# A change to a kernel

A Trainium2 kernel in raw Bass. Each change is traced through the code before it is run; then its result is given, and at the end why.

## The inputs

From the reference program:

~~~python
kernel_name = 'mk_prb_d4_jaxref_r8_e63c30'
~~~

The reference program's inputs, by name, type and shape:

~~~text
L0_attn_x: float32 [4, 1024, 128]
L0_attn_W: float32 [128, 128]
L0_attn_bias: float32 [128]
L0_ffn_W_r: float32 [128, 128]
L0_ffn_W_k: float32 [128, 128]
L0_ffn_W_v: float32 [128, 128]
L0_ffn_mu_r: float32 [128]
L0_ffn_mu_k: float32 [128]
L1_attn_qkv: float32 [128, 3, 16, 64]
L1_attn_out_w: float32 [16, 64, 128]
L1_attn_rpe_bias: float32 [16, 256]
L1_ffn_gate_w: float32 [128, 8]
L1_ffn_gate_b: float32 [8]
L1_ffn_w1: float32 [8, 128, 512]
L1_ffn_b1: float32 [8, 512]
L1_ffn_w2: float32 [8, 512, 128]
L1_ffn_b2: float32 [8, 128]
L1_ffn_ln_g: float32 [128]
L1_ffn_ln_b: float32 [128]
L2_attn_Wq: float32 [128, 128]
L2_attn_Wk: float32 [128, 128]
L2_attn_Wv: float32 [128, 128]
L2_attn_Wo: float32 [128, 128]
L2_ffn_router_w: float32 [128, 8]
L2_ffn_router_b: float32 [8]
L2_ffn_w1: float32 [8, 128, 512]
L2_ffn_b1: float32 [8, 512]
L2_ffn_w2: float32 [8, 512, 128]
L2_ffn_b2: float32 [8, 128]
L2_ffn_ow1: float32 [128, 512]
L2_ffn_ob1: float32 [512]
L2_ffn_ow2: float32 [512, 128]
L2_ffn_ob2: float32 [128]
L3_attn_conv_w: float32 [128, 1, 3]
L3_attn_maa_x: float32 [128]
L3_attn_maa_w: float32 [128]
L3_attn_maa_k: float32 [128]
L3_attn_maa_v: float32 [128]
L3_attn_maa_r: float32 [128]
L3_attn_maa_g: float32 [128]
L3_attn_maa_w1: float32 [128, 160]
L3_attn_maa_w2: float32 [5, 32, 128]
L3_attn_time_decay: float32 [128]
L3_attn_decay_w1: float32 [128, 64]
L3_attn_decay_w2: float32 [64, 128]
L3_attn_Wr: float32 [128, 128]
L3_attn_Wk: float32 [128, 128]
L3_attn_Wv: float32 [128, 128]
L3_attn_Wg: float32 [128, 128]
L3_attn_Wo: float32 [128, 128]
L3_attn_ln_w: float32 [128]
L3_attn_ln_b: float32 [128]
L3_attn_gate_w: float32 [128, 128]
L3_attn_gate_b: float32 [128]
L3_ffn_W_r: float32 [128, 128]
L3_ffn_W_k: float32 [128, 128]
L3_ffn_W_v: float32 [128, 128]
L3_ffn_mu_r: float32 [128]
L3_ffn_mu_k: float32 [128]
~~~

## The kernel

This version passes the check below. Parts that the changes do not touch are left out, as marked.

~~~python
import concourse.bass as bass
from concourse import mybir
from contextlib import ExitStack
import numpy as np
F32 = mybir.dt.float32
BF16 = mybir.dt.bfloat16
U32 = mybir.dt.uint32
I32 = mybir.dt.int32
ALU = mybir.AluOpType
ACT = mybir.ActivationFunctionType
AX = mybir.AxisListType
P = 128
B, T = 4, 1024
N = B * T
NT = N // P
TT = T // P
CH = 512
CT = CH // P
# ... lines 19 to 23 left out
    def sb(self, name, shape, dt=F32):
        return self.ctx.enter_context(self.nc.sbuf_tensor(f"{self.tag}_{name}", shape, dt))
    def ps(self, name, shape=(P, CH), dt=F32):
        return self.ctx.enter_context(self.nc.psum_tensor(f"{self.tag}_{name}", list(shape), dt))
    def sem(self, name):
        s = self.nc.alloc_semaphore(f"{self.tag}_{name}")
        self.sems.append(s)
        return s
    def end(self):
        self.nc.clear_and_free_semaphores(self.sems)
        self.nc.all_engine_barrier()
        self.ctx.close()
def load_columns(sp, sem, dst, src, lo=0, hi=None):
# ... lines 37 to 41 left out
def constants(nc, G, wts, first, small, tab, late):
    ph = Phase(nc, "init")
# ... lines 44 to 46 left out
    H, S = 16, 256
    qstack, kstack = tab["qstack"], tab["kstack"]
# ... lines 49 to 55 left out
        def _(sp):
            lo, n = rpe
            sp.dma_start(G["WA"][0:H, lo:lo + n + 1], wts[0][0:H, lo:lo + n + 1]).then_inc(small_in, 16)
            sp.dma_start(G["X"][:, :, :], G["x_dram"].rearrange("(n p) d -> p n d", p=P)).then_inc(loaded, 16)
            n = 16 + load_columns(sp, loaded, G["WA"], wts[0], 0, first)
            sp.wait_ge(loaded, n)
# ... lines 62 to 106 left out
def layernorm(nc, G, tag, loads=None):
    ph = Phase(nc, tag)
    X, XNT = G["X"], G["XNT"]
    stats = ph.sb("stats", [P, NT, 6])
    mean, half, sq, m2, var, sd, rstd = (ph.sb(n, [P, NT]) for n in ("mean", "half", "sq", "m2", "var", "sd", "rstd"))
    XR = G["XR"]
    H = NT // 2
    NB = 4
# ... lines 115 to 122 left out
            def _(sp):
                loads(sp)
# ... lines 125 to 163 left out
        def _(act):
            def deviation(h):
                cut = slice(h * H, (h + 1) * H)
                act.wait_ge(mv_done, h + 1)
                act.activation(sd[:, cut], var[:, cut], ACT.Sqrt, bias=G["eps"][:, 0:1], scale=0.25).then_inc(sd_done, 1)
            deviation(0)
            for c in range(NT // CT):
                b, h = divmod(c, TT // CT)
                if c == H // CT:
                    deviation(1)
                act.wait_ge(tr_done, c + 1)
                act.copy(XNT[:, b, 1 + h * CH:1 + (h + 1) * CH], pst[c % NB][:, :]).then_inc(out_done, 1)
        @block.tensor
        def _(pe):
            for c in range(NT // CT):
                pe.wait_ge(xn_dve, c + 1)
                if c >= NB:
                    pe.wait_ge(out_done, c - NB + 1)
                for k in range(CT):
                    ins = pe.transpose(pst[c % NB][:, k * P:(k + 1) * P], XR[:, c * CT + k, :], G["ident"][:, :])
                ins.then_inc(tr_done, 1)
    ph.end()
def channel_mix(nc, G, tag, wr, wk, wv, mu_r, mu_k, attn=None):
    ph = Phase(nc, tag)
    X, XNT = G["X"], G["XNT"]
# ... lines 189 to 200 left out
        ph.sem(n) for n in names)
    def tokens(c, by):
        return XNT[:, c // 2, by + c % 2 * CH:by + (c % 2 + 1) * CH]
    with nc.Block() as block:
        @block.vector
        def _(dve):
            def mix(c):
# ... lines 208 to 227 left out
            def add(c):
                dve.wait_ge(tr_done, c + 1)
                rows = X[:, c * CT:(c + 1) * CT, :]
                dve.tensor_tensor(rows, rows, pst[c % NV][:, :].rearrange("p (k d) -> p k d", k=CT), ALU.add).then_inc(x_done, 1)
# ... lines 232 to 246 left out
        def _(act):
            for c in range(NC):
                s = c % 2
                act.wait_ge(rk_done, c + 1)
                act.activation(kr[:, s, :], psk[s][:, :], ACT.Relu).then_inc(relu_done, 1)
                if c >= 2:
                    act.wait_ge(v_done, c - 1)
                act.wait_ge(relu_done, c + 1)
                act.activation(k2[:, s, :], kr[:, s, :], ACT.Square).then_inc(k2_done, 1)
                if c >= 2:
                    act.wait_ge(delta_done, c - 1)
                act.activation(sig[:, s, :], psr[s][:, :], ACT.Sigmoid).then_inc(sig_done, 1)
        @block.tensor
        def _(pe):
# ... lines 261 to 278 left out
            def turn(c):
                s = c % 2
                pe.wait_ge(delta_done, c + 1)
                if c >= NV:
                    pe.wait_ge(x_done, c - NV + 1)
                for k in range(CT):
                    ins = pe.transpose(pst[c % NV][:, k * P:(k + 1) * P], delta[:, s, k * P:(k + 1) * P], G["ident"][:, :])
                ins.then_inc(tr_done, 1)
# ... lines 287 to 300 left out
def attention(nc, G, tag, wq_all, wk_all, wv_all, wo_all, tab, scale, w1, w2, trips, sp_extra, pool_extra, join=None):
    ph = Phase(nc, tag)
    X, XNT = G["X"], G["XNT"]
    XR = G["XR"][:, :, :].rearrange("p n d -> p (n d)")
    HG = 2
    D = P // HG
    QH = P // 2
    first_trip, end_trip = trips
    NG = 2 * (end_trip - first_trip)
    IT = NG * B
# ... lines 311 to 313 left out
    R = C * HG
    K = P - 1
    UNIT = (TT + 1) * P
    NB = 4
    ROUNDS = 3
    TILES = ((0, 1, 6, 7), (2, 3, 4, 5))
    wq, wk, wv, wo = ph.sb("wq", [P, P]), ph.sb("wk", [P, P]), ph.sb("wv", [P, P]), ph.sb("wo", [P, P])
# ... lines 321 to 332 left out
    pS = [ph.ps(f"S{i}") for i in range(NB)]
    pT = [ph.ps(f"T{h}") for h in range(2)]
    pO = ph.ps("O")
    pP = ph.ps("P")
# ... lines 337 to 339 left out
    s_ps, s_sb, p_sb, r_inv, n_sb = (ph.sem(n) for n in ("sps", "ssb", "psb", "rinvs", "nsb"))
    t_ps, t_sb_a, t_sb_d, pv_ps, o_sb, y_ps, x_sb = (
        ph.sem(n) for n in ("tps", "tsba", "tsbd", "pvps", "osb", "yps", "xsb"))
# ... lines 343 to 349 left out
        lo, hi = keys(step % E, c)
        at = base(step % E, c)
# ... lines 352 to 355 left out
    def turned(step, u, c):
        lo, hi = keys(step % E, c)
        front, rest = turned_units[step % 2][u]
        at = base(step % E, c) - CH
# ... lines 360 to 368 left out
        at = 0
# ... lines 370 to 376 left out
    with nc.Block() as block:
# ... lines 378 to 433 left out
        def _(pe):
# ... lines 435 to 447 left out
            def output(p, j):
                if p < 0:
                    return
                if p % B == 0 and j == 0:
                    pe.wait_ge(wo_ok, p // B + 1)
                pe.wait_ge(o_sb, p * 2 + j + 2)
                for t, i in enumerate(TILES[j]):
                    ins = pe.matmul(pP[:, t * P:(t + 1) * P], mU[p % 2][:, i * P:(i + 1) * P], wo[:, :], start=True, stop=True)
                ins.then_inc(y_ps, 1)
# ... lines 457 to 471 left out
            def turn(step, r):
# ... lines 473 to 476 left out
                for u, c in turn_parts(r):
                    v = soft(step, u, c)
                    for j in range(v.shape[1] // P):
                        for h in range(2):
                            rows = slice(h * QH, (h + 1) * QH)
                            ins = pe.transpose(pT[h][:, at:at + QH], v[rows, j * P:(j + 1) * P], G["ident"][rows, rows])
                        at += QH
                ins.then_inc(t_ps, 1)
            def values(step):
# ... lines 486 to 490 left out
                if e % 2 == 0:
                    pe.wait_ge(o_sb, p * 2 + e // 2 + 1)
# ... lines 493 to 577 left out
        def _(act):
# ... lines 579 to 584 left out
            def project_k(p, half):
# ... lines 586 to 588 left out
                act.copy(Kf[:, p % 2, half * CH:(half + 1) * CH], pP[:, :]).then_inc(k_sb, 1)
# ... lines 590 to 597 left out
            def copy(step, r):
                act.wait_ge(t_ps, step * ROUNDS + r + 1)
                for dst, src in halves(step, r, 0):
                    ins = act.copy(dst, src)
                ins.then_inc(t_sb_a, 1)
            def empty(p, h):
                act.wait_ge(pv_ps, p * E + 2 * h + 2)
                act.copy(groups(mU[p % 2].rearrange("p (g t) -> p g t", g=4), h), pO[:, :].rearrange("p (g t) -> p g t", g=2))\
                   .then_inc(o_sb, 1)
            act.sem_inc(t_sb_a, 1)
            act.sem_inc(o_sb, 1)
# ... lines 609 to 640 left out
        def _(dve):
# ... lines 642 to 646 left out
            def bias(step, c, u):
# ... lines 648 to 653 left out
                L = (tile_of(e, c) + 1) * P
                lo, hi = keys(e, c)
                first, end = L - 1 - lo, L - hi - 1
# ... lines 657 to 666 left out
            def copy(step, r):
                dve.wait_ge(t_ps, step * ROUNDS + r + 1)
                for dst, src in halves(step, r, 1):
                    ins = dve.tensor_copy(dst, src)
                ins.then_inc(t_sb_d, 1)
            def inverse(step, part):
# ... lines 673 to 676 left out
                dve.reciprocal(rinv[:, e, part, :], rsum[:, e, part, :]).then_inc(r_inv, 1)
            def add(p, j, hook):
                if p < 0:
                    return
                if join:
                    join["settled"](dve, hook)
                dve.wait_ge(y_ps, p * 2 + j + 1)
                b = p % B
                xv = groups(X[:, b * TT:(b + 1) * TT, :].rearrange("p (g k) d -> p g (k d)", g=4), j)
                dve.tensor_tensor(xv, xv, pP[:, :].rearrange("p (g t) -> p g t", g=2), ALU.add).then_inc(x_sb, 1)
            dve.sem_inc(s_sb, NB)
            dve.sem_inc(t_sb_d, 1)
# ... lines 689 to 699 left out
            for it in range(IT):
                for e in range(E):
                    step = it * E + e
                    copy(step, 0)
                    for u in range(HG):
                        bias(step + 2, 0, u)
                    copy(step, 1)
# ... lines 707 to 709 left out
                    copy(step, 2)
# ... lines 711 to 721 left out
                        for hook in (2 * step, 2 * step + 1):
                            join["vector"](dve, hook, x_sb, max(0, 2 * (it - 1) + max(0, e - 1)))
# ... lines 724 to 730 stand in the diff
    HW = HU // 2
    SR = qstack.shape[1]
# ... lines 733 to 739 stand in the diff
    units, masks = ph.sb("units", [P, 2 * P], BF16), ph.sb("masks", [P, 3, P], BF16)
    maskq, masked = ph.sb("maskq", [P, CH]), ph.sb("masked", [P, 2, CH])
    zeros = w2[:, 0:CH]
    NP = 4
    PT = [w1[:, s * 2 * CH:(s + 1) * 2 * CH].rearrange("p (v t) -> p v t", v=2) for s in range(NP)]
    mx = ph.sb("mx", [P, NS, 2, HW, TT])
    mx2 = ph.sb("mx2", [P, NS, 2, HW, CT])
    ROWS = HU * TT
# ... lines 748 to 753 stand in the diff
    pE = [ph.ps(f"E{i}", (P, 2, CH)) for i in range(2)]
    pO = ph.ps("O")
    sunits = [[(3, 0)], [(1, 0)], [(2, 0), (0, 0)], [(4, 0)], [(5, 0)], [(6, 0)], [(7, 0)], [(5, 1)], [(6, 1), (4, 1)], [(7, 1)]]
    eunits = [[(0, 0)], [(0, 1), (0, 3)], [(0, 2)], [(1, 0)], [(1, 1)], [(1, 2)], [(1, 3)], [(1, 4)], [(1, 5), (1, 7)], [(1, 6)]]
    STEPS = len(sunits)
# ... lines 759 to 764 stand in the diff
    zeroed, consts, cleared = ph.sem("zeroed"), ph.sem("consts"), ph.sem("cleared")
# ... lines 766 to 772 stand in the diff
    def keys(k):
        at = 0
# ... lines 775 to 779 left out
        at = 0
# ... lines 781 to 784 left out
    def width(k):
        return sum(n for _, _, _, n in queries(k))
# ... lines 787 to 792 stand in the diff
    for k in range(LEAD):
        for u in range(HU):
            take("s", 1, k, u)
        if k == 1:
            take("m", 0)
    for it in range(IT):
        for n in range(STEPS):
            if ahead(it, n):
                for u in range(HU):
                    take("s", *ahead(it, n), u)
            if n == OUT1 and it:
                take("o", it - 1, 1)
            if n == MAXIMA and it + 1 < IT:
# ... lines 806 to 812 stand in the diff
            pool.memset(zeros, 0.0).then_inc(zeroed, 1)
            pool.memset(maskq[:, :], 0.0).then_inc(consts, 1)
# ... lines 815 to 819 left out
            pool.affine_select(out=masks[:, :, :], in_=masks[:, :, :], compare_op=ALU.is_ge, fill=-3.0e38,
                               base=-HP, pattern=[[HP, 3], [1, P]], channel_multiplier=-1).then_inc(consts, 1)
# ... lines 822 to 828 stand in the diff
                pool.wait_ge(m_part, it * 3 + 2)
                pool.tensor_copy(mrow[:, 1, :], res).then_inc(m_part, 1)
                pool.wait_ge(m_part, it * 3 + 3)
                pool.tensor_tensor(mrow[:, 2, :], res, mrow[:, 1, :], ALU.subtract).then_inc(m_row, 1)
                if it == 0:
                    pool.wait_ge(R["stored"], 16 * R["stores"])
# ... lines 835 to 841 stand in the diff
                s, h = it % NS, it * HU
                for half in range(2):
                    for dst, src in ((QS, qstack), (KS, kstack)):
# ... lines 845 to 847 left out
            def maxima(it):
                s = it % NS
                for a in range(3):
# ... lines 851 to 854 left out
                    for half in range(2):
                        r = 64 * half + MR + a
                        sp.dma_start(QS[s][r:r + 1, :, :].rearrange("o w (t q) -> o (w t) q", t=TT),
                                     mrow[half * HW * TT:(half + 1) * HW * TT, a, :]).then_inc(mrow_in[s], 16)
# ... lines 859 to 861 left out
            for it in range(IT - 1):
                maxima(it + 1)
                if it + NS < IT:
                    sp.wait_ge(e_ps, (it + 1) * EQ)
# ... lines 866 to 871 left out
        def _(pe):
            def first(it, k, pair):
# ... lines 874 to 876 left out
                at = ring["s", it, k, 2 * pair]
                parts = list(keys(k))
# ... lines 879 to 892 stand in the diff
                s = it % NS
                if q == 0:
                    pe.wait_ge(mrow_in[s], (it // NS + 1) * ROW_IN)
                pe.wait_ge(e_sb, it * EQ + q + 1)
                for c, j, lo, n in queries(q // 2):
# ... lines 898 to 901 left out
                    if diag:
                        for k in range(2):
                            for half in range(2):
                                rows, m = slice(half * HP, (half + 1) * HP), 1 + half - k
                                ins = pe.matmul(pE[q % 2][:, half, lo:lo + (k + 1) * HP], units[rows, m * HP:m * HP + P],
                                                masks[rows, m, 0:(k + 1) * HP], start=False, stop=k == 1)
                ins.then_inc(e_ps, 1)
            def weigh(it, k):
                c = eunits[k][0][0]
                if k in (0, EMPTIED[0]) and it + c:
                    pe.wait_ge(o_sb, 2 * it + c)
                pe.wait_ge(e_sb, it * EQ + 2 * k + 4)
                for c, j, lo, n in queries(k):
                    for u in range(HU):
                        ins = pe.matmul(pO[32 * u:32 * u + 9, CH - n:CH], V9[:, it, u, j, :], PT[(2 * k + u // 2) % NP][:, u % 2, lo:lo + n],
                                        start=(j == 0), stop=(k + 1 in EMPTIED))
                ins.then_inc(weighed, 1)
# ... lines 919 to 927 stand in the diff
            pe.wait_ge(consts, 6)
            for k in range(STEPS):
# ... lines 930 to 936 left out
            for it in range(IT):
                for n in range(STEPS):
# ... lines 939 to 946 left out
                    elif it:
                        weigh(it - 1, STEPS - 1)
                    if n == OUT1 and it:
                        turn_out(it - 1, 1)
                    if n == MAXIMA and it + 1 < IT:
# ... lines 952 to 959 stand in the diff
                w = width(q // 2)
                act.wait_ge(e_ps, it * EQ + q + 1)
                act.activation(PT[q % NP][:, :, 0:w], pE[q % 2][:, :, 0:w], ACT.Exp).then_inc(e_sb, 1)
            def empty(it, c):
                act.wait_ge(weighed, it * STEPS + EMPTIED[c])
# ... lines 965 to 970 stand in the diff
                for n in range(STEPS):
                    if n == 1 and it:
                        empty(it - 1, 1)
# ... lines 974 to 981 stand in the diff
                s = it % NS
# ... lines 983 to 997 stand in the diff
            def rows(it):
                at = ring["m", it]
                dve.wait_ge(ring_in, at + 1)
                if it:
                    dve.wait_ge(m_row, it)
                dve.tensor_scalar(minus, pS[at % SB][0:ROWS, 0:P], -1.0, None, ALU.mult).then_inc(ring_out, 1)
            def normalise(it, c):
                at = ring["o", it, c]
                v = pS[at % SB][:, :].rearrange("p (t u d) -> p t u d", t=CT, u=HU)
# ... lines 1007 to 1015 stand in the diff
            for k in range(LEAD):
                maximum(1, k)
                if k == 1:
                    rows(0)
            for it in range(IT):
                for n in range(STEPS):
                    if ahead(it, n):
                        maximum(*ahead(it, n))
                    if n == OUT1 and it:
                        normalise(it - 1, 1)
                    if n == MAXIMA and it + 1 < IT:
# ... lines 1027 to 1089 stand in the diff
    XNT, XR = G["XNT"], G["XR"]
    E, W, TL = 8, R["width"], R["tiles"]
# ... lines 1092 to 1107 left out
    pL, pC, pD, pE = (ph.ps(n) for n in ("L", "C", "D", "E"))
    const, own, bias_sb, bias_ps, lg_ps, both_sb, cnt_ps, dif_sb, ex_sb = (
        ph.sem(n) for n in ("const", "own", "biassb", "biasps", "lgps", "bothsb", "cntps", "difsb", "exsb"))
    ends_sb, ends_ps, past_sb, eid_ps, rows_out = (
        ph.sem(n) for n in ("endssb", "endsps", "pastsb", "eidps", "rowsout"))
    flat = "p n e -> p (n e)"
    with nc.Block() as block:
        @block.sync
        def _(sp):
            sp.dma_start(R["rows"].rearrange("(n p) d -> p n d", p=P), XR[:, :, :]).then_inc(rows_out, 16)
            sp.wait_ge(const, 1)
            for k in range(TL // 8):
                sp.dma_start(R["slots"][k * 8 * P:(k + 1) * 8 * P, :].rearrange("(p n) d -> p (n d)", p=P), zrows[:, :])\
                  .then_inc(rows_out, 16)
            sp.wait_ge(rows_out, 16 * (1 + TL // 8))
        @block.gpsimd
        def _(pool):
            pool.memset(zrows[:, :], 0.0).then_inc(const, 1)
            pool.iota(io[:, :, :], [[0, NT], [1, E]], base=0, channel_multiplier=0,
                      allow_small_or_imprecise_dtypes=True).then_inc(const, 1)
            pool.iota(steps[:, :, :], [[0, E], [P, NT]], base=0, channel_multiplier=0,
                      allow_small_or_imprecise_dtypes=True).then_inc(const, 1)
            pool.iota(tile_io[:, :], [[1, TL]], base=0, channel_multiplier=0,
                      allow_small_or_imprecise_dtypes=True).then_inc(const, 1)
            pool.memset(zero[:, :], 0.0).then_inc(const, 1)
            pool.memset(part[:, :], 1.0 / P).then_inc(const, 1)
# ... lines 1134 to 1152 left out
        def _(act):
            act.wait_ge(dif_sb, 1)
            act.activation(ex[:, :], dif[:, :], ACT.Exp).then_inc(ex_sb, 1)
        @block.vector
        def _(dve):
# ... lines 1158 to 1162 left out
            dve.tensor_scalar(dg[:, :], G["ident"][0:E, 0:E], gb, None, ALU.mult).then_inc(bias_sb, 1)
# ... lines 1164 to 1216 left out
def moe_tiles(nc, G, w12, b2, R):
    ph = Phase(nc, "f1t")
# ... lines 1219 to 1230 left out
    pY = [ph.ps(f"Y{i}", (P, P)) for i in range(2)]
    BL = TL // 8
    rows_in = [ph.sem(f"rowsin{k}") for k in range(BL)]
    rows_out = [ph.sem(f"rowsout{k}") for k in range(2)]
    w_ok, b_ok, x_ps, x_sb, up, gelu, down, sum_sb, y_sb, spread_ps, spread_sb = (
        ph.sem(n) for n in ("wok", "bok", "xps", "xsb", "up", "gelu", "down", "sumsb", "ysb", "spreadps", "spreadsb"))
    with nc.Block() as block:
        @block.sync
        def _(sp):
            for n in range(3):
                sp.wait_ge(R["sent"][n], 16 * len(range(n, 2 * NT, 3)))
            for k in range(BL):
                sp.dma_start(xs[:, k * 8:(k + 1) * 8, :], slots[k * 8 * P:(k + 1) * 8 * P, :].rearrange("(t p) d -> p t d", p=P))\
                  .then_inc(rows_in[k], 16)
            for k in range(BL):
                sp.wait_ge(y_sb, (k + 1) * 8)
                sp.dma_start(outs[k * 8 * P:(k + 1) * 8 * P, :].rearrange("(t p) d -> p t d", p=P), ys[:, k % 2, :, :])\
                  .then_inc(rows_out[k % 2], 16)
            for k in range(2):
                sp.wait_ge(rows_out[k], 16 * len(range(k, BL, 2)))
        @block.gpsimd
        def _(pool):
            for t in range(TL):
                e = pool.value_load(eid[0:1, t:t + 1], min_val=0, max_val=7)
                if t >= NW:
                    pool.wait_ge(down, t - NW + 1)
                pool.tensor_copy(wb[:, t % NW, :], w12[:, bass.ds(e * EW, EW)]).then_inc(w_ok, 1)
                if t == 0:
                    pool.wait_ge(spread_sb, 2)
                if t >= NW:
                    pool.wait_ge(sum_sb, t - NW + 1)
                pool.tensor_copy(bias[:, t % NW, :], spread[:, bass.ds(e * P, P)]).then_inc(b_ok, 1)
        @block.tensor
        def _(pe):
            def turn(t):
                if t % 8 == 0:
                    pe.wait_ge(rows_in[t // 8], 16)
                if t >= 2:
                    pe.wait_ge(x_sb, t - 1)
                pe.transpose(pX[t % 2][:, :], xs[:, t, 0:P], G["ident"][:, :]).then_inc(x_ps, 1)
# ... lines 1271 to 1303 left out
        def _(act):
            for half in range(2):
                act.wait_ge(spread_ps, half + 1)
                act.copy(spread[:, half * CH:(half + 1) * CH], pU[half][:, :]).then_inc(spread_sb, 1)
            for t in range(TL):
                if t >= 2:
                    act.wait_ge(down, t - 1)
                act.wait_ge(up, t + 1)
                for f in range(FC):
                    act.activation(h[:, t % 2, f, :], pU[t % 2][:, f * P:(f + 1) * P], ACT.Gelu,
                                   bias=wb[:, t % NW, FC * P + f:FC * P + f + 1]).then_inc(gelu, 1)
        @block.vector
        def _(dve):
# ... lines 1317 to 1321 left out
            def outputs(t):
# ... lines 1323 to 1328 left out
                dve.tensor_tensor(y, pY[t % 2][:, :], bias[:, t % NW, :], ALU.add).then_inc(sum_sb, 1)
                dve.wait_ge(sum_sb, t + 1)
                dve.tensor_scalar(y, y, xs[:, t, P:P + 1], None, ALU.mult).then_inc(y_sb, 1)
# ... lines 1332 to 1338 left out
def routing(nc, G, layer):
    W, TL = P + 1, 2 * NT + 8
    def sb(name, shape, dt):
        return layer.enter_context(nc.sbuf_tensor("f1" + name, shape, dt))
    R = dict(width=W, tiles=TL, slot=sb("slot", [P, 2, NT], U32), eid=sb("eid", [1, TL], I32), sel=sb("sel", [8, TL], F32))
    R["ring"] = G["WA"][:, 0:3 * W].rearrange("p (n w) -> p n w", n=3)
    R["share"] = G["WA"][:, 3 * W:3 * W + 2 * NT].rearrange("p (c n) -> p c n", c=2)
    R["rows"] = nc.dram_tensor("f1_rows", [N, P], F32).ap()
    R["slots"] = nc.dram_tensor("f1_slots", [TL * P, W], F32).ap()
    R["outs"] = nc.dram_tensor("f1_outs", [TL * P, P], F32).ap()
    R["marked"], R["gathered"], R["joined"] = (nc.alloc_semaphore("f1_" + n) for n in ("marked", "gathered", "joined"))
    R["ring_in"] = [nc.alloc_semaphore(f"f1_ringin{n}") for n in range(3)]
    R["sent"] = [nc.alloc_semaphore(f"f1_sent{n}") for n in range(3)]
    return R
def dispatch(R):
    ring, ring_in, sent = R["ring"], R["ring_in"], R["sent"]
# ... lines 1355 to 1367 left out
def collect(G, R, wts, join):
# ... lines 1369 to 1371 left out
    def gather(pool, k):
        c, t = divmod(k, NT)
        place = bass.IndirectOffsetOnAxis(ap=R["slot"][:, c, t:t + 1], axis=0)
        if c == 0:
            pool.indirect_dma_start(out=R["acc"][:, t, :], out_offset=None, in_=R["outs"][:, :], in_offset=place)\
                .then_inc(R["gathered"], 16)
        else:
            if t == 0:
                pool.wait_ge(R["gathered"], 16 * NT)
            pool.indirect_dma_start(out=R["acc"][:, t, :], out_offset=None, in_=R["outs"][:, :], in_offset=place,
                                    compute_op=ALU.add).then_inc(R["joined"], 16)
    return fetch, gather
def moe_join(nc, G, rows, R, free):
    X, acc = G["X"], R["acc"]
    used = [0]
    def carve(n):
        lo, used[0] = used[0], used[0] + n
# ... lines 1389 to 1392 left out
    mean, half, sq, m2, var, sd, rstd, shift = (carve(NT) for _ in range(8))
    rows_in, st_done, sd_done, sh_done, on_done, x_done = (
        nc.alloc_semaphore("f1j_" + n) for n in ("rowsin", "st", "sd", "sh", "on", "x"))
# ... lines 1396 to 1406 left out
    def vector(dve, step, x_sb, outputs):
# ... lines 1408 to 1433 left out
        if 0 <= pair < PAIRS and part == 2:
            xv = X[:, 2 * pair:2 * pair + 2, :]
# ... lines 1436 to 1458 left out
    return dict(load=load, settled=settled, vector=vector, scalar=scalar, pool=pool)
def front(nc, G, rw, rb, w1, b1, w2, b2, ow1, ob1, ow2, rows, buf, ybuf, wq, wk, wv, V9, qstack, kstack, scale, R):
    ph = Phase(nc, "f2")
    X, XNT, XR = G["X"], G["XNT"], G["XR"]
# ... lines 1463 to 1468 left out
        lo, used[0] = used[0], used[0] + n
# ... lines 1470 to 1484 left out
        ph.sb(n, [P, NT]) for n in ("eid", "rank", "valid", "inval", "spare", "slot", "scf", "gaf", "tmp"))
# ... lines 1486 to 1489 left out
    pY = [ph.ps(f"Y{i}") for i in range(2)]
    pS = [ph.ps(f"S{i}") for i in range(2)]
    pR = ph.ps("R")
    const, zeroed, scattered, loaded, ob_in = (ph.sem(n) for n in ("const", "zeroed", "scattered", "loaded", "obin"))
    bias_sb, bias_ps, lg_ps, own, one_hot, cnt_ps, slots_done = (
        ph.sem(n) for n in ("biassb", "biasps", "lgps", "own", "onehot", "cntps", "slots"))
    o_up, o_relu, o_down, o_sum, o_add = (ph.sem(n) for n in ("oup", "orelu", "odown", "osum", "oadd"))
    v_ps, v_sb, j_ps, j_high, j_rest, j_mid, j_low = (
        ph.sem(n) for n in ("vps", "vsb", "jps", "jhigh", "jrest", "jmid", "jlow"))
    parts_out = [ph.sem(f"partsout{n}") for n in range(NP)]
    bt_ps, bt_sb, up, act_up, dve_up, down, act_down, yt_ps, yt_sb = (
        ph.sem(n) for n in ("btps", "btsb", "up", "actup", "dveup", "down", "actdown", "ytps", "ytsb"))
# ... lines 1502 to 1510 left out
    with nc.Block() as block:
        @block.sync
        def _(sp):
# ... lines 1514 to 1518 left out
            for j in range(1, JOBS, 2):
                b, s, _, place = job(j)
# ... lines 1521 to 1644 left out
            def turn(n):
                group = groups[n]
                pe.wait_ge(act_down, ready(group))
                if n < 2:
                    pe.wait_ge(bt_sb, len(groups))
                else:
                    pe.wait_ge(yt_sb, n - 1)
                for t in group:
                    ins = pe.transpose(pS[n % 2][:, (t - group[0]) * P:(t - group[0] + 1) * P], yT[:, t * P:(t + 1) * P],
                                       G["ident"][:, :])
                ins.then_inc(yt_ps, 1)
# ... lines 1656 to 1687 left out
            def output(e):
                act.wait_ge(down, e + 1)
                act.activation(yT[:, e * CAP:(e + 1) * CAP], pY[e % 2][:, 0:CAP], ACT.Identity,
                               bias=b2[:, e:e + 1]).then_inc(act_down, 1)
# ... lines 1692 to 1744 left out
            dve.tensor_scalar(dg[:, :], G["ident"][0:E, 0:E], rb, None, ALU.mult).then_inc(bias_sb, 1)
# ... lines 1746 to 1813 left out
def wkv(nc, G, tag, w, mixer, spare, out):
    ph = Phase(nc, tag)
    X, XNT = G["X"], G["XNT"]
# ... lines 1817 to 1824 left out
    r, k, dec, g, gate, xv = (tile(n, True) for n in ("r", "k", "dec", "g", "gate", "xv"))
# ... lines 1826 to 1831 left out
    eps, centre, less = ph.sb("geps", [P, 1]), ph.sb("centre", [P, P]), ph.sb("less", [P, 1])
    pV = kv = [ph.ps(f"V{i}", (P, T)) for i in range(2)]
    pY = ph.ps("Y", (P, T))
# ... lines 1835 to 1846 left out
        ph.sem(n) for n in ("ldx", "lmixed", "lrk", "lrelu", "lk2", "lsig", "lv", "ldelta", "ltr", "lx"))
    stored = ph.sem("stored")
    rows_out = out.rearrange("(n p) d -> p n d", p=P)
    consts, ca_sb, x5_sb, dec_sb, xv_sb, rs_sb, g1_sb, g2_sb, gn_sb, yg_sb = (
        ph.sem(n) for n in ("consts", "casb", "x5sb", "decsb", "xvsb", "rssb", "g1sb", "g2sb", "gnsb", "ygsb"))
    dx1, dx2, xv1, ln_sb, de_sb, yc_sb = (ph.sem(n) for n in ("dx1", "dx2", "xv1", "lnsb", "desb", "ycsb"))
    v_ps, kv_ps, scanned, sum_sb, sr_sb, y_ps, c_ps = (
        ph.sem(n) for n in ("vps", "kvps", "scanned", "sumsb", "srsb", "yps", "cps"))
# ... lines 1855 to 1858 left out
    FIRST = ("t5a", "t5b", "gate", "m_w", "m_k", "d1", "m_v", "d2", "m_r", "k", "m_g", "r", "g")
# ... lines 1860 to 1862 left out
        after = [(kind, b + 1) for kind in NEXT.get(v, ()) if b + 1 < B]
        front = [(kind, b - 1) for kind in LAST.get(v, ()) if b]
        return after + front if v == 6 else front + after
    ring = [(kind, 0, h) for kind in FIRST for h in range(2)]
# ... lines 1867 to 1870 left out
    place = {key: n for n, key in enumerate(ring)}
# ... lines 1872 to 1877 left out
    with nc.Block() as block:
# ... lines 1879 to 1916 left out
        def _(pe):
            def product(kind, b, h):
# ... lines 1919 to 1941 left out
                elif kind in ("d1", "k", "r", "g"):
                    name, weights, rows = {"d1": ("w", "decay_w1", 64), "k": ("k", "Wk", P), "r": ("r", "Wr", P),
# ... lines 1944 to 1970 left out
            def add(n):
                b, v = divmod(n, HK)
                pe.wait_ge(sr_sb, n + 1)
                if v == 0:
                    if b:
                        pe.wait_ge(yg_sb, b)
                    else:
                        pe.wait_ge(l_x, 3)
                for cut in cuts:
                    ins = pe.matmul(pY[:, cut], w["pick"][:, v * P:(v + 1) * P], Sr[v % 2][:, cut], start=(v == 0),
                                    stop=(v == HK - 1), skip_group_check=True)
                ins.then_inc(y_ps, 1)
# ... lines 1983 to 1998 left out
            def turn(c):
                s = SLOT[c]
                pe.wait_ge(l_delta, c + 1)
                for t in range(CT):
                    ins = pe.transpose(high[s][:, t * P:(t + 1) * P], mdelta[s][:, t * P:(t + 1) * P], G["ident"][:, :])
                ins.then_inc(l_tr, 1)
# ... lines 2005 to 2060 left out
        def _(act):
# ... lines 2062 to 2099 left out
            def chunk(c):
# ... lines 2101 to 2107 left out
                if c == EARLY + 1:
                    act.wait_ge(y_ps, NS)
# ... lines 2110 to 2154 left out
        def _(dve):
# ... lines 2156 to 2167 left out
            def mix(name, b):
                kind = "m_" + name
                for h in range(2):
                    cut, n = cuts[h], 2 * b + h + 1
                    dst = xv[b % 2] if name == "v" else mixed[name]
                    dve.wait_ge(c_ps, place[kind, b, h] + 1)
# ... lines 2174 to 2178 left out
            def gated(b):
                dve.wait_ge(y_ps, (b + 1) * HK)
                dve.wait_ge(emptied["gate"], 2 * b + 2)
                dve.tensor_tensor(yg[:, :], pY[:, :], gate[b % 2][:, :], ALU.mult).then_inc(yg_sb, 1)
# ... lines 2183 to 2190 left out
            def output(b):
                for h in range(2):
                    dve.wait_ge(c_ps, place["out", b, h] + 1)
                    lo = b * TT + h * CT
                    dve.tensor_tensor(X[:, lo:lo + CT, :], X[:, lo:lo + CT, :],
                                      bank("out", b, h)[:, :].rearrange("p (k d) -> p k d", k=CT),
                                      ALU.add).then_inc(emptied["out"], 1)
            dve.tensor_tensor(centre[:, :], G["ident"][:, :], w["mean8"], ALU.subtract).then_inc(consts, 1)
# ... lines 2199 to 2207 left out
            def weighed(c):
# ... lines 2209 to 2214 left out
            def collect(c):
                rows = X[:, c * CT:(c + 1) * CT, :]
# ... lines 2217 to 2219 left out
                dve.tensor_tensor(rows, rows, high[SLOT[c]].rearrange("p (k d) -> p k d", k=CT), ALU.add).then_inc(l_x, 1)
# ... lines 2221 to 2286 left out
def pack(inputs):
    a = {k: np.asarray(v) for k, v in inputs.items()}
    cols, at = [[], [], []], {}
# ... lines 2290 to 2293 left out
        at[name] = (part, sum(c.shape[1] for c in cols[part]), m.shape[1])
# ... lines 2295 to 2327 left out
    w2 = a["L3_attn_maa_w2"]
# ... lines 2329 to 2337 left out
    rows = np.stack([a["L1_ffn_ln_g"], a["L1_ffn_ln_b"], a["L2_ffn_ob2"]])
    return [np.ascontiguousarray(np.concatenate(c, 1)) for c in cols] + [np.ascontiguousarray(rows)], at
def build(nc, x, wts, rows, out, at, stages="0f1g23h"):
    with ExitStack() as ctx:
        def sb(name, shape, dt=F32):
            return ctx.enter_context(nc.sbuf_tensor(name, shape, dt))
        G = dict(X=sb("X", [P, NT, P]), XNT=sb("XNT", [P, B, TP]), XR=sb("XR", [P, NT, P]),
                 WA=sb("WA", [P, max(wts[0].shape[1], wts[2].shape[1])]), ident=sb("ident", [P, P]),
                 tri=sb("tri", [P, P]), ones=sb("ones", [P, P]), eps=sb("eps", [P, 1]), x_dram=x)
        G["in1"], G["in2"], G["tab_out"] = (nc.alloc_semaphore(n) for n in ("in1", "in2", "tabout"))
        inner = ExitStack()
        G["WB"] = inner.enter_context(nc.sbuf_tensor("WB", [P, wts[1].shape[1]], F32))
        def w(name, rows=P):
            part, lo, n = at[name]
            return (G["WA"], G["WB"], G["WA"])[part][0:rows, lo:lo + n]
        tab1 = nc.dram_tensor("tab1", [16, P - 1 + T], F32).ap()
        qstack = nc.dram_tensor("qstack", [B * 16, 54, T], BF16).ap()
        kstack = nc.dram_tensor("kstack", [B * 16, 54, T], BF16).ap()
        with ExitStack() as late:
            later = constants(nc, G, wts, at["rpe"][1], (at["rpe"][1:], at["slopes"][1:]), dict(tab1=tab1, qstack=qstack, kstack=kstack),
# ... lines 2358 to 2366 left out
        low, high = w("w12")[:, 0:4 * T], w("w12")[:, 4 * T:8 * T]
        with ExitStack() as layer:
# ... lines 2369 to 2371 left out
            moe_tiles(nc, G, w("w12"), w("b2", 8), R)
            R["acc"] = layer.enter_context(nc.sbuf_tensor("f1acc", [P, NT, P], F32))
            join = moe_join(nc, G, rows, R, at["L1q"][1])
            attention(nc, G, "a1b", *qkvo, tab1, 64 ** -0.5, low, high, (1, 4), *collect(G, R, wts, join), join)
        layernorm(nc, G, "n2", lambda sp: sp.wait_ge(G["in2"], G["in2_n"]))
        if "2" in stages:
# ... lines 2378 to 2388 stand in the diff
        if "3" in stages:
            names = ("conv_w maa_x maa_w maa_k maa_v maa_r maa_g time_decay ln_w ln_b gate_b maa_w1 maa_w2 decay_w1 decay_w2 "
# ... lines 2391 to 2393 left out
            free = wts[2].shape[1]
            spare = [G["WA"][:, lo:lo + T] for lo in range(free, G["WA"].shape[1] - T + 1, T)]
            rows = G["XR"][:, :, :].rearrange("p n d -> p (n d)")
            spare += [rows[:, lo:lo + T] for lo in range(0, NT * P, T)]
            wkv(nc, G, "a3", aw, tuple(w("L3" + n) for n in ("W_r", "W_k", "W_v", "mu_r", "mu_k")), spare, out)
def kernel(**inputs):
# ... lines 2400 to 2402 left out
    packed, at = pack(inputs)
    x = np.ascontiguousarray(np.asarray(inputs["L0_attn_x"]).reshape(N, P))
    arrays = {"in_x": x} | {f"in_w{i}": m for i, m in enumerate(packed)}
    args = {k: nc.dram_tensor(k, list(v.shape), F32, kind="ExternalInput").ap() for k, v in arrays.items()}
# ... lines 2407 to 2410 left out
~~~

## The check

Each version is built for the chip and then run in the instruction-level simulator with its race detector on. The run must end, and the outputs must be finite and agree with the reference within bounds. A version can fail by a data race, a semaphore race, a deadlock, NaN or inf, wrong values, a read of memory that it has not written, or a refusal by the build. The simulator fills memory that was never written with NaN and refuses most reads of bytes that still belong to an earlier tile.

## Change 1, to the kernel above

~~~diff
--- before.py
+++ after.py
@@ -724,7 +724,7 @@
             for j in range(2):
                 add(IT - 1, j, 2 * ALL)
     ph.end()
-def alibi_attention(nc, G, V9, qstack, kstack, w1, w2, ybuf, R):
+def alibi_attention(nc, G, V9, qstack, kstack, w1, w2, ybuf, wo, R):
     ph = Phase(nc, "a2")
     HU = V9.shape[2]
     IT = V9.shape[1]
@@ -733,7 +733,7 @@
     MR = SR - 6
     ROW = (slice(0, SR), slice(64, 64 + SR))
     NS = 3
-    mix = G["XR"][:, :, :].rearrange("p a b -> p (a b)").rearrange("p (i t c) -> p i t c", i=IT, t=TT)
+    mix = G["XR"]
     QS = [ph.sb(f"QS{s}", [P, HW, T], BF16) for s in range(NS)]
     KS = [ph.sb(f"KS{s}", [P, HW, T], BF16) for s in range(NS)]
     HP = P // 2
@@ -748,6 +748,7 @@
     minus, res = w2[0:ROWS, 3 * CH:3 * CH + P], w2[0:ROWS, 3 * CH + P:3 * CH + 2 * P]
     mrow = ph.sb("mrow", [ROWS, 3, P], BF16)
     OT = w2[:, CH:3 * CH].rearrange("p (c t) -> p c t", c=2)
+    mT = w2[:, 4 * CH:6 * CH].rearrange("p (c t) -> p c t", c=2)
     rinv = ph.sb("rinv", [P, 2, CT, HU])
     SB = 3
     pS = [ph.ps(f"S{i}") for i in range(SB)]
@@ -759,6 +760,7 @@
     LEAD = 5
     EMPTIED = (3, 10)
     MAXIMA, OUT0, OUT1 = 5, 6, 2
+    MIX = ((8, 0), (3, 1))
     EQ = STEPS * 2
     LOADS = 16 * 4
     ROW_IN = 16 * 6
@@ -766,7 +768,8 @@
     stack_in = [ph.sem(f"stackin{s}") for s in range(NS)]
     mrow_in = [ph.sem(f"mrowin{s}") for s in range(NS)]
     ring_in, ring_out, m_part, m_row = (ph.sem(n) for n in ("ringin", "ringout", "mpart", "mrow"))
-    e_ps, e_sb, weighed, o_sb, r_inv = (ph.sem(n) for n in ("eps", "esb", "weighed", "osb", "rinvs"))
+    e_ps, e_sb, weighed, o_sb, r_inv, turned = (
+        ph.sem(n) for n in ("eps", "esb", "weighed", "osb", "rinvs", "turned"))
     def ahead(it, n):
         at, k = (it + 1, n + LEAD) if n < STEPS - LEAD else (it + 2, n + LEAD - STEPS)
         return (at, k) if at < IT else None
@@ -787,6 +790,12 @@
     ring = {}
     def take(*use):
         ring[use] = len(ring)
+    def finished(it, n):
+        if it % HU == HU - 1 and n == MIX[0][0]:
+            return it // HU, 0
+        if it and it % HU == 0 and n == MIX[1][0]:
+            return it // HU - 1, 1
+        return None
     for k in range(STEPS):
         for u in range(HU):
             take("s", 0, k, u)
@@ -806,7 +815,21 @@
                 take("m", it + 1)
             if n == OUT0:
                 take("o", it, 0)
+            if finished(it, n):
+                take("t", *finished(it, n))
+            if n and finished(it, n - 1):
+                take("y", *finished(it, n - 1))
     take("o", IT - 1, 1)
+    take("t", B - 1, 1)
+    take("y", B - 1, 1)
+    by_scalar = sorted(at for use, at in ring.items() if use[0] == "t")
+    def vectors(at):
+        return at - sum(k < at for k in by_scalar)
+    def free(pe, at):
+        if at - SB in by_scalar:
+            pe.wait_ge(turned, by_scalar.index(at - SB) + 1)
+        elif at >= SB:
+            pe.wait_ge(ring_out, vectors(at - SB) + 1)
     with nc.Block() as block:
         @block.gpsimd
         def _(pool):
@@ -822,7 +845,7 @@
             pool.affine_select(out=units[:, :], in_=units[:, :], compare_op=ALU.not_equal, fill=1.0,
                                base=-HP, pattern=[[1, 2 * P]], channel_multiplier=-1).then_inc(consts, 1)
             for it in range(IT):
-                pool.wait_ge(ring_out, SB + ring["m", it] + 1)
+                pool.wait_ge(ring_out, vectors(ring["m", it]) + 1)
                 pool.tensor_copy(mrow[:, 0, :], minus).then_inc(m_part, 1)
                 pool.wait_ge(m_part, it * 3 + 1)
                 pool.tensor_tensor(res, minus, mrow[:, 0, :], ALU.subtract).then_inc(m_part, 1)
@@ -835,7 +858,7 @@
                 for t in range(it * NT // IT, (it + 1) * NT // IT):
                     place = bass.IndirectOffsetOnAxis(ap=R["place"][:, t:t + 1], axis=0)
                     pool.indirect_dma_start(out=G["X"][:, t, :], out_offset=None, in_=ybuf[:, :], in_offset=place,
-                                            compute_op=ALU.add).then_inc(R["gathered"], 16)
+                                            compute_op=ALU.add).then_inc(R["gathered"][t // TT], 16)
         @block.sync
         def _(sp):
             def load(it):
@@ -879,14 +902,15 @@
                 for i, c, lo, n in parts:
                     for half in range(2):
                         if lo == 0:
-                            pe.wait_ge(ring_out, at + half + 1)
+                            free(pe, at + half)
                         ins = pe.matmul(pS[(at + half) % SB][:, lo:lo + n], QS[s][ROW[half], pair, i * P:(i + 1) * P],
                                         KS[s][ROW[half], pair, c * CH:c * CH + n], start=True, stop=True)
                         if (i, c) == sunits[k][-1]:
                             ins.then_inc(ring_in, 1)
             def turn_maxima(it):
                 at = ring["m", it]
-                pe.wait_ge(ring_out, max(at, SB + ring["s", it, STEPS - 1, HU - 1]) + 1)
+                pe.wait_ge(ring_out, vectors(ring["s", it, STEPS - 1, HU - 1]) + 1)
+                free(pe, at)
                 pe.transpose(pS[at % SB][0:ROWS, 0:P], mx[:, it % NS, :, :, :].rearrange("p h w t -> p (h w t)"),
                              G["ident"][:, :]).then_inc(ring_in, 1)
             def second(it, q):
@@ -919,9 +943,24 @@
             def turn_out(it, c):
                 at = ring["o", it, c]
                 pe.wait_ge(o_sb, 2 * it + c + 1)
-                pe.wait_ge(ring_out, at + 1)
+                free(pe, at)
                 for t in range(CT):
                     ins = pe.transpose(pS[at % SB][:, t * P:(t + 1) * P], OT[:, c, t * P:(t + 1) * P], G["ident"][:, :])
+                ins.then_inc(ring_in, 1)
+            def turn_mix(b, h):
+                at = ring["t", b, h]
+                it = b * HU + HU - 1
+                pe.wait_ge(ring_out, vectors(ring["o", it, h]) + 1)
+                free(pe, at)
+                for j in range(CT):
+                    ins = pe.transpose(pS[at % SB][:, j * P:(j + 1) * P], mix[:, b * TT + h * CT + j, :], G["ident"][:, :])
+                ins.then_inc(ring_in, 1)
+            def output(b, h):
+                at = ring["y", b, h]
+                pe.wait_ge(turned, 2 * b + h + 1)
+                free(pe, at)
+                for j in range(CT):
+                    ins = pe.matmul(pS[at % SB][:, j * P:(j + 1) * P], mT[:, h, j * P:(j + 1) * P], wo, start=True, stop=True)
                 ins.then_inc(ring_in, 1)
             pe.wait_ge(zeroed, 1)
             pe.matmul(pO[:, :], zeros[:, 0:P], zeros, start=True, stop=True).then_inc(cleared, 1)
@@ -952,8 +991,14 @@
                         turn_maxima(it + 1)
                     if n == OUT0:
                         turn_out(it, 0)
+                    if finished(it, n):
+                        turn_mix(*finished(it, n))
+                    if n and finished(it, n - 1):
+                        output(*finished(it, n - 1))
             weigh(IT - 1, STEPS - 1)
             turn_out(IT - 1, 1)
+            turn_mix(B - 1, 1)
+            output(B - 1, 1)
         @block.scalar
         def _(act):
             def exponentials(it, q):
@@ -965,6 +1010,12 @@
                 if it:
                     act.wait_ge(ring_in, ring["o", it - 1, c] + 1)
                 act.copy(OT[:, c, :], pO[:, :]).then_inc(o_sb, 1)
+            def copy_mix(b, h):
+                if b:
+                    act.wait_ge(ring_in, ring["y", b - 1, h] + 1)
+                at = ring["t", b, h]
+                act.wait_ge(ring_in, at + 1)
+                act.copy(mT[:, h, :], pS[at % SB][:, :]).then_inc(turned, 1)
             act.sem_inc(e_sb, 2)
             act.wait_ge(cleared, 1)
             for it in range(IT):
@@ -974,8 +1025,11 @@
                     if n == EMPTIED[0] + 1:
                         empty(it, 0)
                     exponentials(it, 2 * n)
+                    if n and finished(it, n - 1):
+                        copy_mix(*finished(it, n - 1))
                     exponentials(it, 2 * n + 1)
             empty(IT - 1, 1)
+            copy_mix(B - 1, 1)
         @block.vector
         def _(dve):
             def maximum(it, k):
@@ -983,15 +1037,15 @@
                 for u in range(HU):
                     at = ring["s", it, k, u]
                     dve.wait_ge(ring_in, at + 1)
-                    if at >= 2:
-                        dve.wait_ge(ring_out, SB + at - 1)
+                    if vectors(at) >= 2:
+                        dve.wait_ge(ring_out, vectors(at) - 1)
                     for i, c, lo, n in keys(k):
                         peak = mx[:, s, u % 2, u // 2, i:i + 1]
                         before = mx2[:, s, u % 2, u // 2, i - CT:i - CT + 1]
                         if c < i // CT:
                             ins = dve.tensor_reduce(before, pS[at % SB][:, lo:lo + n], AX.X, ALU.max)
                         else:
-                            ins = dve.tensor_tensor_reduce(out=masked[:, at % 2, lo:lo + n], in0=pS[at % SB][:, lo:lo + n],
+                            ins = dve.tensor_tensor_reduce(out=masked[:, vectors(at) % 2, lo:lo + n], in0=pS[at % SB][:, lo:lo + n],
                                                            in1=maskq[:, CH - n:CH], scale=1.0, scalar=before if c else -3.0e38,
                                                            op0=ALU.add, op1=ALU.max, accum_out=peak)
                     ins.then_inc(ring_out, 1)
@@ -1007,9 +1061,17 @@
                 dve.wait_ge(ring_in, at + 1)
                 dve.reciprocal(rinv[:, c, :, :], v[:, :, :, 8]).then_inc(r_inv, 1)
                 dve.wait_ge(r_inv, 2 * it + c + 1)
-                dve.tensor_tensor(mix[:, it, c * CT:(c + 1) * CT, :].rearrange("p t (u d) -> p t u d", u=HU), v[:, :, :, 0:8],
+                b, g = divmod(it, HU)
+                rows = mix[:, b * TT + c * CT:b * TT + (c + 1) * CT, g * HU * 8:(g + 1) * HU * 8]
+                dve.tensor_tensor(rows.rearrange("p t (u d) -> p t u d", u=HU), v[:, :, :, 0:8],
                                   rinv[:, c, :, :].unsqueeze(3).to_broadcast([P, CT, HU, 8]), ALU.mult).then_inc(ring_out, 1)
-            dve.sem_inc(ring_out, SB)
+            def add(b, h):
+                at = ring["y", b, h]
+                dve.wait_ge(ring_in, at + 1)
+                dve.wait_ge(R["gathered"][b], 16 * TT)
+                c = b * TT + h * CT
+                xv = G["X"][:, c:c + CT, :]
+                dve.tensor_tensor(xv, xv, pS[at % SB][:, :].rearrange("p (k d) -> p k d", k=CT), ALU.add).then_inc(ring_out, 1)
             dve.wait_ge(consts, 6)
             for k in range(STEPS):
                 maximum(0, k)
@@ -1027,63 +1089,10 @@
                         rows(it + 1)
                     if n == OUT0:
                         normalise(it, 0)
+                    if n and finished(it, n - 1):
+                        add(*finished(it, n - 1))
             normalise(IT - 1, 1)
-    ph.end()
-def alibi_out(nc, G, wo, R):
-    ph = Phase(nc, "a2o")
-    X = G["X"]
-    mix = G["XR"][:, :, :].rearrange("p a b -> p (a b)").rearrange("p (i t c) -> p i t c", i=4 * B, t=TT)
-    rows = ph.sb("rows", [P, 2, CT, 4, 32])
-    mT = ph.sb("mT", [P, 2, CH])
-    pT = [ph.ps(f"T{i}") for i in range(2)]
-    pY = [ph.ps(f"Y{i}") for i in range(2)]
-    r_sb, t_ps, t_sb, y_ps, y_sb = (ph.sem(n) for n in ("rsb", "tps", "tsb", "yps", "ysb"))
-    chunks = NT // CT
-    with nc.Block() as block:
-        @block.tensor
-        def _(pe):
-            def turn(c):
-                if c >= 2:
-                    pe.wait_ge(t_sb, c - 1)
-                pe.wait_ge(r_sb, c + 1)
-                for j in range(CT):
-                    ins = pe.transpose(pT[c % 2][:, j * P:(j + 1) * P],
-                                       rows[:, c % 2, j, :, :].rearrange("p g d -> p (g d)"), G["ident"][:, :])
-                ins.then_inc(t_ps, 1)
-            turn(0)
-            for c in range(chunks):
-                if c + 1 < chunks:
-                    turn(c + 1)
-                pe.wait_ge(t_sb, c + 1)
-                if c >= 2:
-                    pe.wait_ge(y_sb, c - 1)
-                for j in range(CT):
-                    ins = pe.matmul(pY[c % 2][:, j * P:(j + 1) * P], mT[:, c % 2, j * P:(j + 1) * P], wo,
-                                    start=True, stop=True)
-                ins.then_inc(y_ps, 1)
-        @block.scalar
-        def _(act):
-            for c in range(chunks):
-                act.wait_ge(t_ps, c + 1)
-                if c >= 2:
-                    act.wait_ge(y_ps, c - 1)
-                act.copy(mT[:, c % 2, :], pT[c % 2][:, :]).then_inc(t_sb, 1)
-        @block.vector
-        def _(dve):
-            def gather(c):
-                b, h = divmod(c, TT // CT)
-                if c >= 2:
-                    dve.wait_ge(t_ps, c - 1)
-                dve.tensor_copy(rows[:, c % 2, :, :, :].rearrange("p t g d -> p g t d"),
-                                mix[:, 4 * b:4 * b + 4, h * CT:(h + 1) * CT, :]).then_inc(r_sb, 1)
-            gather(0)
-            dve.wait_ge(R["gathered"], 16 * NT)
-            for c in range(chunks):
-                if c + 1 < chunks:
-                    gather(c + 1)
-                dve.wait_ge(y_ps, c + 1)
-                xv = X[:, c * CT:(c + 1) * CT, :]
-                dve.tensor_tensor(xv, xv, pY[c % 2][:, :].rearrange("p (k d) -> p k d", k=CT), ALU.add).then_inc(y_sb, 1)
+            add(B - 1, 1)
     ph.end()
 def moe_route(nc, G, gw, gb, R):
     ph = Phase(nc, "f1r")
@@ -2378,11 +2387,10 @@
             buf = nc.dram_tensor("slots", [8 * 160 + N, P], F32).ap()
             ybuf = nc.dram_tensor("slot_out", [8 * 160 + 1, P], F32).ap()
             with nc.sbuf_tensor("V9", [P, 4 * B, 4, TT, 9], F32) as V9, nc.sbuf_tensor("f2place", [P, NT], U32) as place:
-                R = dict(place=place, stores=3, stored=nc.alloc_semaphore("f2_stored"), gathered=nc.alloc_semaphore("f2_gathered"))
+                R = dict(place=place, stores=3, stored=nc.alloc_semaphore("f2_stored"), gathered=[nc.alloc_semaphore(f"f2_gathered{b}") for b in range(B)])
                 front(nc, G, w("rw"), w("rb", 8), w("x1"), w("xb1"), w("x2"), w("xb2"), w("ow1"), w("ob1"), w("ow2"), rows, buf,
                       ybuf, w("L2q"), w("L2k"), w("L2v"), V9, qstack, kstack, 8 ** -0.5, R)
-                alibi_attention(nc, G, V9, qstack, kstack, w("w12")[:, 0:4 * T], w("w12")[:, 4 * T:8 * T], ybuf, R)
-                alibi_out(nc, G, w("L2o"), R)
+                alibi_attention(nc, G, V9, qstack, kstack, w("w12")[:, 0:4 * T], w("w12")[:, 4 * T:8 * T], ybuf, w("L2o"), R)
         inner.close()
         in3 = nc.alloc_semaphore("in3")
         layernorm(nc, G, "n3", lambda sp: sp.wait_ge(in3, load_columns(sp, in3, G["WA"], wts[2])))
~~~

### Trace

1. The hunks, in order.
 - Signature gains `wo`. `mix` becomes `G["XR"]` itself, [P, 32, 128], token-major.
 - `mT = w2[:, 4*CH:6*CH]`, `MIX`, and semaphore `turned` are added.
 - `finished`, ring uses "t" and "y", `by_scalar`, `vectors` and `free` are added.
 - Pool's `ring_out` wait loses its SB offset, and the gather increments `gathered[t // TT]`.
 - Tensor engine: `first`, `turn_maxima` and `turn_out` use `free`; `turn_mix` and `output` are added.
 - Scalar: `copy_mix`. Vector: `masked` slot by `vectors(at)`, new `mix` slice, `sem_inc(ring_out, SB)` removed, `add` added.
 - `alibi_out` is removed; `gathered` becomes four semaphores.

2. Sizes. `mix[:, 4*b:4*b + 4, ...]` in the removed code gives four groups per batch, and `i=4 * B` there gives IT=16. V9 is [P, 16, 4, 8, 9], so HU=4, IT=16, HW=2. `finished` fires at it=3,7,11,15 with n=8 (h=0), at it=4,8,12 with n=3 (h=1), and (3,1) comes after the loop.

3. Do ring numbers follow issue order? In each trip the takes are s(ahead), o(it-1,1), m, o(it,0), t, y. The printed Tensor order is turn_out, turn_maxima, turn_out 0, turn_mix, output, with `first` earlier in the trip. The tail is o(15,1), t(3,1), y(3,1) in both. Each use increments `ring_in` once, so `ring_in >= at + 1` identifies it.

4. Is the counting of `ring_out` right without the SB seed? Vector consumes every use but "t", in ring order: maximum, normalise(it-1,1), rows, normalise(it,0), add. Use `at` therefore finishes at count `vectors(at)+1`. `free(at)` for at=0,1,2 waits on nothing. At at=3 it waits for 0+1=1, the first maximum done. Pool's wait is `vectors(m)+1`, which is rows(it) done. The increments all come from one FIFO engine, so no foreign increment can fill a count.

5. `masked[:, vectors(at) % 2]`: index v reuses the slot of v-2, and `wait_ge(ring_out, vectors(at) - 1)` means index v-2 has finished. At v=2 it waits for 1. The slot parity now follows the vector index, so a skipped "t" between two maxima does not disturb it.

6. Bank reuse around a "t". Let t(0,0)=T, in it=3, n=8. In n=9 the four s uses take T+1..T+4 and y takes T+5. Bank T%3 is next written by T+3, and `at - SB in by_scalar` makes it wait `turned >= 1`. `by_scalar` in sorted order is (0,0),(0,1),(1,0)..., so index 2b+h matches `copy_mix` order. T+1, T+2 and T+4 wait on vector counts. The Scalar read and the Tensor write never share a bank unordered, which is what the Trainium skill's PSUM page demands.

7. Can the `turned` wait deadlock? In it=3, n=9, T+3 and T+4 are `first(..., pair 1)`. `copy_mix` sits behind `exponentials(it, 18)`, which needs `second(it, 18)` on the Tensor queue. If pair 1 came before `second(it, 18)`, the queues would block each other. The interleaving lines 939 to 946 are left out. Pair 1 placed after `second(it, 2n)` clears it: exp 18 runs, `copy_mix` follows, then T+3 is released. Splitting `first` by pair, with `copy_mix` placed between the two exponentials, fits that arrangement, but the printed lines do not settle it. The next wait, `second(it, 19)`, needs e_sb of 19+1 with a seed of 2, that is, exp through 17, which is already ahead of `copy_mix`.

8. The same place for h=1: it=4, n=3 takes T; n=4 does s T+1..T+4. Scalar at n=4 runs `empty(4,0)`, needing `weighed` 43, then exp(8), then `copy_mix(0,1)`. weigh(4,2) is issued in n=3 if the step weighs n-1, as the printed `elif it: weigh(it - 1, STEPS - 1)` branch suggests. `empty(4,0)` also needs ring_in of o(3,0), long past. The answer hangs again only on pair 1's position, as in step 7.

9. `output(b,h)` waits `turned >= 2b+h+1` at the end of n=9 or n=4. Everything before `copy_mix` on Scalar was issued earlier on the Tensor queue under the step 7 order. Vector's `add` follows maximum(ahead) of the same trip, and the Tensor queue needs nothing later from Vector to reach `output`. No cycle there.

10. The tail. From it=15, `ahead` is None, so the ring is o(14,1), o(15,0), t(3,0)=T, y(3,0)=T+1, o(15,1)=T+2, t(3,1)=T+3, y(3,1)=T+4. o(15,1) frees against T-1=o(15,0); t(3,1) against T through `turned >= 7`; y(3,1) against T+1, add(3,0). Scalar does `empty(15,1)` and then `copy_mix(3,1)`; Vector does normalise(15,1) and add(3,1). The orders agree.

11. Does `turn_mix` read complete rows? It reads 128 columns of four tiles. normalise writes columns `g*32:(g+1)*32` for g=0..3, iterations 4b..4b+3. It waits `vectors(ring["o", it, h]) + 1` with it=4b+3, the last of the four on the FIFO Vector queue, so all four have finished. For h=1 that normalise runs at n=2 of the next iteration, before n=3. The column order g, u, d is the removed `p g d` order, and token tile b*8+h*4+j matches X. No later iteration writes batch b's rows.

12. `mT`: the other w2 pieces are zeros 0:512, OT 512:1536, minus/res 1536:1792, and mT is 2048:3072 of 4096 columns. All declaration lines are printed or in the diff, so nothing else sits there. `copy_mix` writes before `output` reads (`turned`). Rewriting for b waits `ring_in` of y(b-1,h), the last reader's matmuls. Both orders are closed.

13. Operands: the transposes take [128,128] fp32 and an identity. The matmul computes mT.T @ wo, tokens by channels, 512 columns in one bank, each piece start and stop. Vector's `add` has one PSUM input. `wo` was already passed without indexing, so it is an access pattern.

14. Removed block: its waits were r_sb, t_ps, t_sb, y_ps, y_sb and `gathered >= 16*NT`. The new `add` waits `gathered[b] >= 128`. Pool gathers two tiles per it, so batch b takes eight DMAs from its=4b..4b+3, 8·16=128 exactly. The full total is awaited, so partial counts cannot pass. The remaining gathers touch other tiles of X. Pool reaches it=4b+3 after rows(4b+3), issued at iteration 4b+2, n=5, so `add` waits on no later work of its own queue.

15. `minus` and `mx`: `turn_maxima` waits for the last maximum and for its bank separately, replacing the max of the two. Inside normalise the local name `rows` shadows the function only locally. PSUM stays at 3+4+1=8 banks; SBUF shrinks.

16. Weighing: no fault in the printed lines. The riskiest new access is the Tensor write to the bank that `copy_mix` reads; `pe.wait_ge(turned, by_scalar.index(at - SB) + 1)` closes it. The residual risk is a deadlock if the unprinted interleaving puts pair 1 before `second(it, 2n)`. The forecast is that it passes.

Verdict before the run: it passes the check (chance of passing: 85 in 100).

### Result

The version passed the check. It also gave the right result on a Trainium2 chip.

## Why change 1 passed

A near version failed with a data race:

~~~text
RaceCondition: Single-core race (core 0)
WRITE(a2_masked) without proper synchronization with prior op WRITE(a2_masked) which is DVE instruction #3862, but this WRITE is only synchronized with DVE instructions through #3861.
[cut]
~~~

From that version to this one:

~~~diff
--- before.py
+++ after.py
@@ -1046,5 +1046,5 @@
                             ins = dve.tensor_reduce(before, pS[at % SB][:, lo:lo + n], AX.X, ALU.max)
                         else:
-                            ins = dve.tensor_tensor_reduce(out=masked[:, at % 2, lo:lo + n], in0=pS[at % SB][:, lo:lo + n],
+                            ins = dve.tensor_tensor_reduce(out=masked[:, vectors(at) % 2, lo:lo + n], in0=pS[at % SB][:, lo:lo + n],
                                                            in1=maskq[:, CH - n:CH], scale=1.0, scalar=before if c else -3.0e38,
                                                            op0=ALU.add, op1=ALU.max, accum_out=peak)
~~~

The easiest place to break was the `masked` scratch, which has two slots. A "t" use takes a ring number, but Vector never handles it. At it=4, n=3 the ring runs: four maxima of `sunits[8]`, the last at T-1, then "t" at T; n=4 then opens with a maximum of `sunits[9]` at T+1. Both have c equal to `i // CT`, so both write `masked`; the maxima around the "t" of it=3, n=8 are of `sunits[3]` and `sunits[4]`, which run only `tensor_reduce` and do not write it. T-1 and T+1 have the same parity, yet on Vector they are neighbours, v-1 and v.

The wait before use v, `dve.wait_ge(ring_out, vectors(at) - 1)`, proves only that use v-2 has finished. Slot `vectors(at) % 2` has v-2 as its last possible writer, so wait and slot agree on both sides of a "t".

The near version chose the slot by `at % 2` and kept that wait. Its maximum at T+1 overwrote the slot of use v-1, one use past the wait. The message fits: the prior `a2_masked` write is #3862, ordering reaches only #3861. It does not name the uses; the pair across a "t" is likely. In the older passing kernel Vector handled every ring use, so `at % 2` and its wait counted the same things.

The deciding rule, that a same-engine rewrite on Vector must be synchronized with the earlier write for the checker, comes from the message; the counts come from the code.

The trace in hindsight. The forecast was right. Step 5 decided it: use v reuses the slot of v-2, the wait covers v-2, and the parity skips "t". Step 4 supports it, since `ring_out` counts Vector's uses only.

Step 15 is false in "SBUF shrinks": no `ph.sb` line of the attention phase changes, `mT` is carved from `w2`, and the removed tiles belonged to a separate phase.

Steps 7, 8 and 9 rested on the left-out interleaving of `first` and `second`; the pass settles that the feared cycle with `copy_mix` does not occur. Step 16 named the PSUM bank as riskiest, while the near run failed in the place step 5 had closed.

To carry over. When a ring gains a use that one engine does not handle, check that engine's scratch-slot parity and its reuse wait together: both must count the same uses, tried on the two neighbours on either side of the new use.
